# A change to a kernel

A Trainium2 kernel in raw Bass. Each change is traced through the code before it is run; then its result is given, and at the end why.

## The inputs

From the reference program:

~~~python
kernel_name = 'mk_cond_seq_d2_seqx_r8_f9d781'
~~~

The reference program's inputs, by name, type and shape:

~~~text
x: float32 [4, 256, 256]
pos_BxS: int32 [4, 256]
cond_2048: float32 [4, 256]
L0_cond_ln1_w: float32 [256]
L0_cond_ln1_tw: float32 [256, 256]
L0_cond_ln2_w: float32 [256]
L0_cond_ln2_tw: float32 [256, 256]
L0_cond_Wq: float32 [256, 256]
L0_cond_Wk: float32 [32, 256]
L0_cond_Wv: float32 [32, 256]
L0_cond_Wo: float32 [256, 256]
L0_cond_Wg: float32 [1024, 256]
L0_cond_Wu: float32 [1024, 256]
L0_cond_Wd: float32 [256, 1024]
L1_cond_W_ada: float32 [512, 256]
L1_cond_b_ada: float32 [512]
L1_cond_Wq: float32 [256, 256]
L1_cond_Wkd: float32 [64, 256]
L1_cond_Wku: float32 [64, 64]
L1_cond_Wvu: float32 [64, 64]
L1_cond_Wo: float32 [256, 256]
~~~

## The kernel

This version passes the check below. Parts that the changes do not touch are left out, as marked.

~~~python
from contextlib import ExitStack
import numpy as np
import concourse.bass as bass
from concourse import mybir
ALU = mybir.AluOpType
ACT = mybir.ActivationFunctionType
AX_X = mybir.AxisListType.X
F32 = mybir.dt.float32
F32R = mybir.dt.float32r
BF16 = mybir.dt.bfloat16
I32 = mybir.dt.int32
P = 128
B, S, C = 4, 256, 256
RING = 8
NT = B * S // P
HALVES = S // P
CF = C // P
H0, D0 = 8, 32
QK0 = (H0 + 1) * D0
INTER = 1024
NI = INTER // P
EPS0 = 1e-6
H1, D1, G1 = 16, 16, 4
LATENT = 64
KV1 = G1 * D1
EPS1 = 1e-5
BLOCK, WINDOW, GLOBAL_EVERY = 128, 32, 64
MASKED = -1e30
QUERIES = [(0, 128), (128, 176), (176, 256)]
KEYS = [
# ... lines 31 to 35 left out
KCOL = [0, 128, 128 + 37]
WIDE = 162
TWO_PI = 2.0 * np.pi
ROUND = 1.5 * 2.0 ** 23
# ... lines 40 to 42 left out
PI_SAFE = 3.1415925
def masked(q, k):
    return (abs(q - k) > WINDOW and k % GLOBAL_EVERY != 0) or k // BLOCK > q // BLOCK
# ... lines 46 to 71 left out
def context_rows(layer):
    heads = [((2 * side + slot) * (2, 4)[layer] + k * (1, 2)[layer]) for side in range(2) for k in range(2) for slot in range(2)]
    width = (D0, 2 * D1)[layer]
    return np.concatenate([np.arange(width) + h * (D0, D1)[layer] for h in heads])
def build_two_blocks(nc, d, out):
    with ExitStack() as ctx:
        def sb(name, shape, dt=F32):
            return ctx.enter_context(nc.sbuf_tensor(name, shape, dt))
        def sem(name):
            return ctx.enter_context(nc.semaphore(name))
        bank = [ctx.enter_context(nc.psum_tensor(f"bank{i}", [P, 512], F32)) for i in range(8)]
        ident = sb("ident", [P, P])
# ... lines 84 to 141 left out
        w_o1 = early[:, 7424:7424 + CF * C].rearrange("p (f o) -> p f o", f=CF)
# ... lines 143 to 145 left out
        ctxs = sb("ctxs", [P, 2, C])
        ctxT = sb("ctxT", [P, 2, S])
# ... lines 148 to 186 left out
        wo_done = sem("wo_done"); x1_done = sem("x1_done")
# ... lines 188 to 194 left out
        q1_turned = sem("q1_turned"); qT1_first = sem("qT1_first"); qT1_second = sem("qT1_second")
        k_ones = sem("k_ones"); v1_filled = sem("v1_filled"); k_zeros = sem("k_zeros"); sums_copied = sem("sums_copied"); tok_done = sem("tok_done")
        S_UNITS = [8, 12]
        ST_UNITS = 8
        def s_unit(layer, b, u):
            return (0 if layer == 0 else B * S_UNITS[0]) + b * S_UNITS[layer] + u
        def st_unit(layer, b, i):
            return layer * B * ST_UNITS + b * ST_UNITS + i
        def turn(layer, b):
            return layer * B + b
        def rows_moved(n):
            return 16 * (n // 2 + 1) if n < B else 16 * (B // 2 + 2 * ((n - B) // 2 + 1))
        BANK_S, BANK_ST, BANK_PV, BANK_CT, BANK_MISC = (0, 1), (2, 3), (4, 5), 6, 7
        SLOTS = B * ST_UNITS
        PV_LAG = 2
        AT_TURN_MAX, AT_COPY_MAX = 4 - ST_UNITS, 5 - ST_UNITS
        AT_SUMS, AT_TOK, AT_NORM = (7, 11), (8, 12), (9, 13)
        AT_TURN, AT_CTXT, AT_OUT, AT_RESIDUAL, AT_SQUARES, AT_SECOND = 14, 15, 16, 17, 18, 19
        AT_COND2, AT_VECTORS = 21, 22
        AT_SCALE_XN, AT_TURN_XN, AT_H_HI, AT_H_LO = (23, 23, 28, 28), (24, 25, 29, 30), (25, 26, 30, 31), (26, 27, 31, 32)
        def ready(slot, slots):
            return [t for t, at in enumerate(slots) if at == slot]
        def due(slot, offset):
            b, rest = divmod(slot - offset, ST_UNITS)
            return [b] if rest == 0 and 0 <= b < B else []
        EARLY = ({6: 2, 7: 6}, {4: 4, 5: 4, 6: 4})
        FIRST = (4, 4)
        LEAD, PACE = (13, 14), (2, 4)
        def early_units(layer, t):
            first = sum(n for at, n in EARLY[layer].items() if at < t)
            return range(first, first + EARLY[layer].get(t, 0))
        def score_units(layer, slot):
            per = S_UNITS[layer]
            upto = lambda n: min(B * per, (n + LEAD[layer]) * per // ST_UNITS, per + FIRST[layer] + PACE[layer] * (n + 1))
            return [divmod(g, per) for g in range(upto(slot - 1) if slot >= 0 else per, upto(slot))]
        BANK_XN = (0, 1, 0, 1, 6, 7, 6, 7)
        VECTOR_COPIES = 2
        K_COPIES = [(6, 7), (8, 9), (10, 11)] + [()] * 5
# ... lines 233 to 235 left out
        def _(sp):
            def load(dst, name, done, pat=None, **kw):
                src = d[name]
                sp.dma_start(dst, src.rearrange(pat, **kw) if pat else src).then_inc(done, 16)
            load(cond_t[:], "cond_t", ld_cond, "(f p) b -> p f b", p=P)
            load(ln_w[:], "ln_w", ld_cond)
            load(tw1, "tw1", ld_cond, "(f p) o -> p f o", p=P)
            for b in range(B):
                sp.dma_start(hT[:, :, b * S:(b + 1) * S], d["x_t"].rearrange("(f p) t -> p f t", p=P)[:, :, b * S:(b + 1) * S]).then_inc(ld_xt[b], 16)
                if b == 0:
                    load(w_qkv[:], "w_qkv", ld_qkv, "(f p) o -> p f o", p=P)
            load(w_o0[:], "w_o0", ld_wo0, "(f p) o -> p f o", p=P)
            load(rope_q1[:], "c_rope_q", ld_l1, "p h (a c) -> p h a c", a=3)
            load(rope_k1[:], "c_rope_k", ld_l1, "p h (a c) -> p h a c", a=3)
            load(w_kd, "w_kd", ld_l1, "(f p) o -> p f o", p=P)
            load(w_kv, "w_kv", ld_l1)
            load(w_q1, "w_q1", ld_l1, "(f p) o -> p f o", p=P)
            load(w_o1, "w_o1", ld_l1, "(f p) o -> p f o", p=P)
            sp.wait_ge(qkv_done, NT)
            load(tw2, "tw2", ld_cond2, "(f p) o -> p f o", p=P)
            load(w_ada, "w_ada", ld_cond2, "(f p) o -> p f o", p=P)
            for layer in range(2):
                for b in range(B):
                    sp.wait_ge(mt_copied, turn(layer, b) + 1)
                    rows = max_rows[:, turn(layer, b) % 2, :].bitcast(F32)
                    if layer == 0:
                        sp.dma_start(qT[3 * D0:3 * D0 + 2, b, :, :].bitcast(F32), rows[0:2 * H0, :]).then_inc(m_rows[b % 2], 16)
                        continue
                    for par in range(2):
                        at = 64 * par + 3 * D1
                        sp.dma_start(qT1[at:at + 2, b, :, :].bitcast(F32),
                                     rows[H1 * par:H1 * par + H1, :]).then_inc(m_rows[b % 2], 16)
            for b in range(B):
                sp.wait_ge(x1_done, turn(1, b) + 1)
                sp.dma_start(out.rearrange("b (h p) f -> b p h f", p=P)[b], x[:, 2 * b:2 * b + 2, :]).then_inc(stored, 16)
            sp.wait_ge(stored, 16 * B)
        @block.gpsimd
        def _(pool):
            pool.memset(minus_half[:], -0.5).then_inc(const_ready, 1)
            pool.memset(v0[:, :, D0:2 * D0], 1.0).then_inc(const_ready, 1)
            def rstd0(i):
                pool.wait_ge(meansq_done, i + 1)
                pool.tensor_tensor(rstd[:, 0, 4 * i:4 * i + 4], meansq[:, 0, 4 * i:4 * i + 4], minus_half[:, 0:4], ALU.pow).then_inc(rstd_done, 1)
            pool.wait_ge(const_ready, 2)
            rstd0(0)
            pool.wait_ge(ld_id, 48)
            pool.tensor_scalar(ident_r[:], ident[:], 1.0, 1.0, ALU.mult, ALU.mult).then_inc(const_ready, 1)
            for i in range(2):
                pool.tensor_scalar(k_parts[:, i, 3 * D0:4 * D0].rearrange("p (a c) -> p a c", a=2),
                                   ones2[:, :].unsqueeze(1).broadcast_to([P, 2, D1]), 1.0, 1.0,
                                   ALU.mult, ALU.mult).then_inc(k_ones, 1)
            def sum0(t):
                n = t % 2
                pool.wait_ge(rope_mul, t + 1)
                if t >= 2:
                    pool.wait_ge(lo_done, t - 1)
                    pool.wait_ge(hi_done, t - 1)
                pool.tensor_tensor(roped[:, n, :], rope_c[:, n, :], rope_s[:, n, :], ALU.add).then_inc(rope_add, 1)
            def lo0(t):
                n = t % 2
                pool.wait_ge(hi_done, t + 1)
                q = q0_parts[:, n]
                pool.tensor_tensor(q[:, :, 1, :], roped[:, n, 0:H0 * D0].rearrange("p (h c) -> p h c", h=H0), q[:, :, 0, :], ALU.subtract)
                pool.tensor_tensor(k_parts[:, n, 2 * D0:3 * D0], roped[:, n, H0 * D0:QK0], k_parts[:, n, 0:D0], ALU.subtract).then_inc(lo_done, 1)
# ... lines 300 to 305 left out
            lo0(NT - 1)
            pool.tensor_scalar(ident_b[:], ident[:], 1.0, 1.0, ALU.mult, ALU.mult).then_inc(const_ready, 1)
            pool.tensor_scalar(mask_b[:], mask_f, 1.0, 1.0, ALU.mult, ALU.mult).then_inc(const_ready, 1)
            chunks = [(d[("w_g", "w_u")[g]][f * P:(f + 1) * P, :], w_gu_hi[:, g, f, :], w_gu_lo[:, g, f, :])
# ... lines 310 to 312 left out
            def load_chunk(n):
                dst = stage[:, n % 2, :] if n < 2 * CF else stage[:, n % 2, :].rearrange("p (j o) -> p j o", o=C)
                pool.dma_start(dst, chunks[n][0]).then_inc(ld_mlp[n % 2], 16)
            def split_chunk(n):
                _, hi, lo = chunks[n]
                src = stage[:, n % 2, :] if n < 2 * CF else stage[:, n % 2, :].rearrange("p (j o) -> p j o", o=C)
                pool.wait_ge(ld_mlp[n % 2], 16 * (n // 2 + 1))
                pool.tensor_scalar(hi, src, 1.0, 1.0, ALU.mult, ALU.mult).then_inc(split_w, 1)
                pool.wait_ge(split_w, 2 * n + 1)
                pool.tensor_tensor(lo, src, hi, ALU.subtract).then_inc(split_w, 1)
                if n + 2 < len(chunks):
                    pool.wait_ge(split_w, 2 * n + 2)
                    load_chunk(n + 2)
# ... lines 326 to 332 left out
            def rstd1(t):
                pool.wait_ge(meansq_done, 3 + B + t)
                pool.tensor_tensor(rstd[:, 2, t:t + 1], meansq[:, 2, t:t + 1], minus_half[:, 0:1], ALU.pow).then_inc(rstd_done, 1)
            def around_v1(tiles):
                for tile in tiles:
                    pieces = tile[:, 0:4 * G1 * D1].rearrange("p (g a e) -> p g a e", g=G1, a=4)
                    pool.memset(pieces[:, :, 0:3:2, :], 0.0).then_inc(v1_filled, 1)
                    pool.memset(pieces[:, :, 3, :], 1.0).then_inc(v1_filled, 1)
                    pool.memset(tile[:, 4 * G1 * D1:], 0.0).then_inc(v1_filled, 1)
            def q1_sum(t):
                n = t % 2
                pool.wait_ge(q1mul, t + 1)
                if t >= 2:
                    pool.wait_ge(q1lo, t - 1)
                pool.tensor_tensor(roped[:, n, 0:C], rope_c[:, n, 0:C], rope_s[:, n, 0:C], ALU.add).then_inc(q1add, 1)
            def q1_lo(t):
                n = t % 2
                pool.wait_ge(q1hi, t + 1)
                q = q1_parts[:, n]
                pool.tensor_tensor(q[:, :, 1, :], roped[:, n, 0:C].rearrange("p (h c) -> p h c", h=H1), q[:, :, 0, :], ALU.subtract).then_inc(q1lo, 1)
# ... lines 353 to 362 left out
            def zero_rows(b, r):
                if b or r:
                    pool.wait_ge(k_zeros, 2 * b + r)
                pool.memset(kT1[b][64 * (1 - r):64 * (2 - r), :, r, :].bitcast(F32), 0.0).then_inc(k_zeros, 1)
# ... lines 367 to 386 left out
        def _(pe):
            def mm(o, l, r, start=True, stop=True):
                return pe.matmul(o, l, r, start=start, stop=stop, skip_group_check=True)
# ... lines 390 to 394 left out
            def project0(t):
                n = t % 2
                pe.wait_ge(hT_ready, t // 2 + 1)
                if t >= 2:
                    pe.wait_ge(rope_mul, t - 1)
                    pe.wait_ge(v0_done, t - 1)
                for k in range(CF):
                    last = mm(bank[n][:, 0:QK0 + D0], hT[:, k, t * P:(t + 1) * P], w_qkv[:, k, :], k == 0, k == CF - 1)
                last.then_inc(qkv_done, 1)
# ... lines 404 to 421 left out
            def scores(layer, b, u):
                unit = s_unit(layer, b, u)
                o = bank[BANK_S[unit % 2]]
                if u == 0 and layer == 0:
                    pe.wait_ge(qT_act, 2 * b + 2)
                    pe.wait_ge(qT_dve, 2 * b + 2)
                    pe.wait_ge(kT_done, 2 * b + 2)
                    if b == 0:
                        pe.wait_ge(rope_mul, NT)
                        pe.wait_ge(v0_done, NT)
                if u == 0 and layer == 1:
                    pe.wait_ge(qT1_first, 2 * b + 2)
                    pe.wait_ge(qT1_second, 2 * b + 2)
                    pe.wait_ge(kT1_act, 3 * b + 3)
                    pe.wait_ge(kT1_dve, 3 * b + 3)
                    pe.wait_ge(k_zeros, 2 * b + 2)
                    if b == 0:
                        pe.wait_ge(const_ready, 5)
                        pe.wait_ge(q1mul, 1)
                        pe.wait_ge(v1_done, B)
                        pe.wait_ge(kmul_done, B)
                if unit >= 2 and not (layer == 1 and b == 0 and u < 2):
                    pe.wait_ge(max_done, unit - 1)
                if layer == 0:
                    half, pair = divmod(u, 4)
                    for j in range(2):
                        last = mm(o[:, j * S:(j + 1) * S], qT[0:3 * D0, b, 2 * pair + j, half * P:(half + 1) * P],
                                  kT[0:3 * D0, b * S:(b + 1) * S])
                else:
                    if u < 4:
                        pairs, q0, kc, width, mc = (2 * u, 2 * u + 1), 0, 0, P, 0
                    else:
                        pairs, q0, kc, width, mc = (u - 4,), P, KCOL[1], WIDE, P
                    count = 2 * len(pairs)
                    og = o[:].rearrange("p (j c) -> p j c", j=count)[:, :, 0:width]
                    mm(og, ident_b[:], mask_b[:, mc:mc + width].unsqueeze(1).broadcast_to([P, count, width]), True, False)
                    for n, pair in enumerate(pairs):
                        last = mm(og[:, 2 * n:2 * n + 2, :], qT1[:, b, pair, q0:q0 + P], kT1[b][:, pair // 2, :, kc:kc + width], False, True)
                last.then_inc(s_done, 1)
            def turn_max(layer, b):
                n = turn(layer, b)
                pe.wait_ge(max_split, n + 1)
                if layer == 0 and b == 0:
                    pe.wait_ge(s_ready, 2)
                elif b == 0:
                    pe.wait_ge(x1_done, B)
                    pe.wait_ge(q1mul, 6)
                else:
                    pe.wait_ge(mt_copied, n)
                    if n - 2 > 0:
                        pe.wait_ge(x1_done, layer * B + max(0, b - 2))
                for half in range(HALVES):
                    m = 2 * (H0, H1)[layer]
                    last = mm(bank[BANK_MISC][0:m, half * P:(half + 1) * P], max_parts[:, n % 2, half, 0:m], ident_r[:])
                last.then_inc(mt_done, 1)
            def scores_t(layer, b, i):
                unit = st_unit(layer, b, i)
                o = bank[BANK_ST[unit % 2]]
                if i == 0:
                    pe.wait_ge(m_rows[b % 2], rows_moved(turn(layer, b)))
                    if b == 0:
                        pe.wait_ge((qT_act, qT1_first)[layer], NT)
                        pe.wait_ge((qT_dve, qT1_second)[layer], NT)
                        if layer == 0:
                            pe.wait_ge(kT_done, NT)
                        else:
                            pe.wait_ge(kT1_act, 3 * B)
                            pe.wait_ge(kT1_dve, 3 * B)
                if unit >= 2 and not (layer == 1 and b == 0 and i < 2):
                    pe.wait_ge(exp_done, unit - 1)
                side, second, slot = i // 4, i // 2 % 2, i % 2
                if layer == 0:
                    pair, kh = 2 * side + slot, second
                    last = mm(o[:], kT[0:3 * D0 + 2, b * S + kh * P:b * S + (kh + 1) * P],
                              qT[0:3 * D0 + 2, b, 2 * pair:2 * pair + 2, :])
                else:
                    g, par = 2 * side + slot, second
                    og = o[:].rearrange("p (j q) -> p j q", j=2)
                    mm(og, ident_b[:], mask_b[:, P + WIDE:].unsqueeze(1).broadcast_to([P, 2, S]), True, False)
                    for (q0, q1), kc in zip(QUERIES, KCOL):
                        last = mm(og[:, :, q0:q1], kT1[b][:, g, par, kc:kc + P], qT1[:, b, 2 * g:2 * g + 2, q0:q1], False, True)
                last.then_inc(st_done, 1)
            def pv(layer, b, i):
# ... lines 505 to 514 left out
                if layer == 0:
                    mm(o, v0[:, 2 * b + second, :], p.rearrange("p k s q -> p s k q"), second == 0, second == 1).then_inc(pv_done, 1)
                    return
                g = 2 * side + slot
# ... lines 519 to 522 left out
                last.then_inc(pv_done, 1)
            def turn_sums(layer, b, side):
                n = 2 * turn(layer, b) + side
                pe.wait_ge(sums_copied, n + 1)
                if side:
                    pe.wait_ge(ctx_done, n)
                elif n:
                    pe.wait_ge(ctxT_done, n // 2)
                for i in range(4):
                    last = pe.transpose(bank[BANK_CT][:, i * P:(i + 1) * P], sums_v[:, side, i * P:(i + 1) * P], ident[:])
                last.then_inc(tok_done, 1)
            def turn_ctx(layer, b):
                n = turn(layer, b)
                pe.wait_ge(ctx_done, 2 * n + 2)
                for side in range(2):
                    for half in range(HALVES):
                        last = pe.transpose(bank[BANK_CT][:, (2 * side + half) * P:(2 * side + half + 1) * P],
                                            ctxs[:, side, half * P:(half + 1) * P], ident[:])
                last.then_inc(ct_done, 1)
            def out_proj(layer, b):
                n = turn(layer, b)
                pe.wait_ge(ctxT_done, n + 1)
                pe.wait_ge(mt_copied, layer * B + min(b + 3, B))
                if n:
                    pe.wait_ge(x1_done, n)
                if layer == 0 and b == 0:
                    pe.wait_ge(ld_wo0, 16)
                w = w_o0 if layer == 0 else w_o1
                for half in range(HALVES):
                    for k in range(2):
                        last = mm(bank[BANK_MISC][:, half * C:(half + 1) * C], ctxT[:, k, half * P:(half + 1) * P], w[:, k, :], k == 0, k == 1)
                last.then_inc(wo_done, 1)
            def turn_xn(t):
                pe.wait_ge(xn_done, t + 1)
                if t == 0:
                    pe.wait_ge(s_ready, 8)
                if t == 4:
                    pe.wait_ge(ctxT_done, B)
                if t == 5:
                    pe.wait_ge(x1_done, B)
                if t in (2, 3, 6, 7):
                    pe.wait_ge(hlo_done, t - 1)
                for k in range(CF):
                    last = pe.transpose(bank[BANK_XN[t]][:, k * P:(k + 1) * P], xn[:, t % 2, k * P:(k + 1) * P], ident[:])
                last.then_inc(xnT_done, 1)
            def three(o, hi_l, lo_l, hi_r, lo_r, first, last):
                mm(o, hi_l, hi_r, first, False)
                mm(o, lo_l, hi_r, False, False)
                return mm(o, hi_l, lo_r, False, last)
            def gate_up(c, j):
# ... lines 573 to 576 left out
                if n == 0:
                    pe.wait_ge(split_w, 4 * CF)
                    pe.wait_ge(exp_done, B * ST_UNITS)
                if n >= 2:
                    pe.wait_ge(silu_done, n - 1)
# ... lines 582 to 596 left out
                    last = three(bank[4 + t % 2][:, 0:C], act_hi[:, j, ts], act_lo[:, j, ts], w_d_hi[:, j, :], w_d_lo[:, j, :], j == 0, j == NI - 1)
                last.then_inc(down_done, 1)
            def cond2():
                pe.wait_ge(ld_cond2, 32)
                pe.wait_ge(max_done, B * S_UNITS[0])
                for i, w in enumerate([(tw2, 0), (tw2, 1), (w_ada, 0), (w_ada, 1), (w_ada, 2), (w_ada, 3)]):
                    for k in range(CF):
                        last = mm(bank[BANK_S[0]][:, B * i:B * i + B], w[0][:, k, w[1] * P:(w[1] + 1) * P], cond_t[:, k, :], k == 0, k == CF - 1)
                last.then_inc(cond2_done, 1)
            def attention(layer):
                for b, u in score_units(layer, -1):
                    scores(layer, b, u)
                for slot in range(SLOTS + PV_LAG if layer == 0 else SLOTS + AT_OUT - ST_UNITS + 1):
                    if slot < SLOTS:
                        scores_t(layer, *divmod(slot, ST_UNITS))
                    for b, u in score_units(layer, slot):
                        scores(layer, b, u)
                    if slot % 2 == 1:
                        for unit in (slot - PV_LAG - 1, slot - PV_LAG):
                            if 0 <= unit < SLOTS:
                                pv(layer, *divmod(unit, ST_UNITS))
                    if layer == 0:
                        if slot == AT_COND2:
                            cond2()
                        for t in ready(slot, AT_TURN_XN):
                            turn_xn(t)
                    for b in due(slot, AT_TURN_MAX):
                        turn_max(layer, b)
                    for side in range(2):
                        for b in due(slot, AT_TOK[side]):
                            turn_sums(layer, b, side)
                    for b in due(slot, AT_TURN):
                        turn_ctx(layer, b)
                    for b in due(slot, AT_OUT):
                        out_proj(layer, b)
# ... lines 632 to 657 left out
            def turn_ln(t):
                pe.wait_ge(ln_done, t + 1)
                if t == 0:
                    pe.wait_ge(hlo_done, NT)
                if t >= 2:
                    pe.wait_ge(h1_done, 2 * (t - 1))
                for k in range(CF):
                    last = pe.transpose(bank[6 + t % 2][:, k * P:(k + 1) * P], xn[:, t % 2, k * P:(k + 1) * P], ident[:])
                last.then_inc(lnT_done, 1)
            def latent(c):
                pe.wait_ge(h1_done, 8 * (c + 1))
                if c == 0:
                    pe.wait_ge(silu_done, 2 * NI)
                for k in range(CF):
                    last = mm(bank[(0, 6)[c]][0:LATENT, :], w_kd[:, k, :], hT[:, k, c * 512:(c + 1) * 512], k == 0, k == 1)
                last.then_inc(c_done, 1)
# ... lines 674 to 696 left out
            def project_q1(t):
# ... lines 698 to 704 left out
                if t >= 3:
                    pe.wait_ge(q1mul, t - 1 if t < NT - 1 else t)
                for k in range(CF):
                    last = mm(bank[BANK_Q1[t]][:, 0:C], hT[:, k, t * P:(t + 1) * P], w_q1[:, k, :], k == 0, k == 1)
# ... lines 709 to 758 left out
                    turn_k1(2, 1)
                if t == 1:
                    turn_k1(2, 2)
                    turn_k1(3, 0)
                if t == 2:
                    turn_k1(3, 1)
                    turn_k1(3, 2)
                for u in early_units(1, t):
                    scores(1, 0, u)
                if t == 6:
                    turn_max(1, 0)
            attention(1)
        @block.scalar
        def _(act):
            act.dma_start(pos_i[:], d["pos"]).then_inc(ld_tab, 16)
            act.dma_start(inv_freq[:], d["c_inv_freq"]).then_inc(ld_tab, 16)
            for i in range(2):
                act.dma_start(x[:, 4 * i:4 * i + 4, :], d["x"].rearrange("b (h p) f -> p (b h) f", p=P)[:, 4 * i:4 * i + 4, :]).then_inc(ld_x[i], 16)
            act.dma_start(ident[:], d["c_ident"]).then_inc(ld_id, 16)
            act.dma_start(ones2[:], d["c_ones"]).then_inc(ld_id, 16)
            act.dma_start(mask_f, d["c_mask"]).then_inc(ld_id, 16)
            for t in range(NT):
                if t % 4 == 0:
                    act.wait_ge(ld_x[t // 4], 16)
                if t == TRIG_BEFORE:
# ... lines 784 to 788 left out
            def hi0(t):
                n = t % 2
                act.wait_ge(rope_add, t + 1)
                if t >= 2:
                    act.wait_ge(qk_turned, 3 * (t - 1))
                act.activation(q0_parts[:, n, :, 0:3:2, :], roped[:, n, 0:H0 * D0].rearrange("p (h c) -> p h c", h=H0)
                               .unsqueeze(2).broadcast_to([P, H0, 2, D0]), ACT.Copy)
                act.activation(k_parts[:, n, 0:2 * D0].rearrange("p (a c) -> p a c", a=2),
                               roped[:, n, H0 * D0:QK0].unsqueeze(1).broadcast_to([P, 2, D0]), ACT.Copy).then_inc(hi_done, 1)
            def value0(t):
                act.wait_ge(rope_mul, t + 1)
                if t % 4 == 0:
                    act.wait_ge(rstd_done, 1 + t // 4)
                act.activation(v0[:, t, 0:D0], bank[t % 2][:, QK0:QK0 + D0], ACT.Copy, scale=rstd[:, 0, t:t + 1]).then_inc(v0_done, 1)
            def qT0(t):
                act.wait_ge(qk_turned, 3 * t + 1)
                act.activation(qT[0:3 * D0, t // 2, 0:4, (t % 2) * P:(t % 2 + 1) * P],
                               bank[2 + 2 * (t % 2)][0:3 * D0, :].rearrange("p (h c) -> p h c", h=4), ACT.Copy).then_inc(qT_act, 1)
                act.wait_ge(qk_turned, 3 * t + 3)
                act.activation(kT[:, t * P:(t + 1) * P], bank[6][:, 0:P], ACT.Copy).then_inc(kT_done, 1)
            value0(0)
            for t in range(NT):
# ... lines 811 to 816 left out
            def exp(layer, b, i):
                unit = st_unit(layer, b, i)
                act.wait_ge(st_done, unit + 1)
                if unit == 0:
                    act.wait_ge(const_ready, 5)
                if unit >= RING:
                    act.wait_ge(pv_done, unit - RING + 1)
                act.activation(probs[:, unit % RING, :], bank[BANK_ST[unit % 2]][:], ACT.Exp,
                               scale=float((D0, D1)[layer]) ** -0.5).then_inc(exp_done, 1)
            def copy_sums(layer, b, side):
                n = 2 * turn(layer, b) + side
                act.wait_ge(pv_done, st_unit(layer, b, 4 * side + 3) + 1)
                if n >= 2:
                    act.wait_ge(tok_done, n - 1)
                act.activation(sums_v[:, side, :], bank[BANK_PV[side]][:], ACT.Copy).then_inc(sums_copied, 1)
            def copy_ctxT(layer, b):
                n = turn(layer, b)
                act.wait_ge(ct_done, n + 1)
                if n:
                    act.wait_ge(wo_done, n)
                act.activation(ctxT[:].rearrange("p k q -> p (k q)"), bank[BANK_CT][:], ACT.Copy).then_inc(ctxT_done, 1)
            def sumsq1(b):
                act.wait_ge(x1_done, b + 1)
                for t in (2 * b, 2 * b + 1):
                    act.wait_ge(sumsq_done, NT + t)
                    act.activation(squares, x[:, t, :], ACT.Square, accum_out=sumsq[:, 1, t:t + 1]).then_inc(sumsq_done, 1)
            def h_hi_part(t):
                act.wait_ge(xnT_done, t + 1)
                if t == 0:
                    act.wait_ge(s_ready, 8)
                for k in range(CF):
                    last = act.activation(h_hi[:, k, t * P:(t + 1) * P], bank[BANK_XN[t]][:, k * P:(k + 1) * P], ACT.Copy,
                                          scale=s2[:, k, t // 2:t // 2 + 1])
                last.then_inc(hhi_done, 1)
            def silu_part(c, j):
                n = c * NI + j
                act.wait_ge(gate_done, n + 1)
                if n >= 2:
                    act.wait_ge(prod_done, n - 1)
                act.activation(silu[:, n % 2, :], bank[n % 2][:], ACT.Silu).then_inc(silu_done, 1)
            def act_hi_part(c, j):
                n = c * NI + j
                act.wait_ge(prod_done, n + 1)
                act.activation(act_hi[:, j, c * 512:(c + 1) * 512], prod[:, n % 2, :], ACT.Copy).then_inc(acthi_done, 1)
            def attention(layer):
                for slot in range(SLOTS + (AT_SUMS[1], AT_CTXT)[layer] - ST_UNITS + 1):
                    if slot < SLOTS:
                        exp(layer, *divmod(slot, ST_UNITS))
                    for side in range(2):
                        for b in due(slot, AT_SUMS[side]):
                            copy_sums(layer, b, side)
                    for b in due(slot, AT_CTXT):
                        copy_ctxT(layer, b)
                    if layer == 0:
                        for b in due(slot, AT_SQUARES):
                            sumsq1(b)
                        for t in ready(slot, AT_H_HI):
                            h_hi_part(t)
# ... lines 875 to 896 left out
            def h1_part(t):
                act.wait_ge(lnT_done, t + 1)
                for k in range(CF):
                    act.activation(hT[:, k, t * P:(t + 1) * P], bank[6 + t % 2][:, k * P:(k + 1) * P], ACT.Identity,
                                   scale=s3[:, k, t // 2:t // 2 + 1], bias=shift3[:, k, t // 2:t // 2 + 1]).then_inc(h1_done, 1)
            def latent_copies(c):
                act.wait_ge(c_done, c + 1)
                src = bank[(0, 6)[c]][0:LATENT, :].rearrange("p (b s) -> p b s", b=2)
                dst = cT[:, 2 * c:2 * c + 2, :, :]
                for (tile, at, keys) in ((0, 0, slice(0, 128)), (1, 0, slice(0, 65, 64)), (1, 2, slice(96, 222)),
                                         (2, 0, slice(131, 256)), (2, 125, slice(0, 129, 64))):
                    width = len(range(keys.start, keys.stop, keys.step or 1))
                    act.activation(dst[:, :, tile, at:at + width], src[:, :, keys], ACT.Copy).then_inc(cT_done, 2)
            def values1(b):
                act.wait_ge(kv_done, b + 1)
                if b == 0:
                    act.wait_ge(actlo_done, 2 * NI)
                for c in range(3):
                    last = act.activation(v1[b][c][:, 0:4 * G1 * D1].rearrange("p (g a e) -> p g a e", g=G1, a=4)[:, :, 1, :], bank[1][:, c * P + KV1:(c + 1) * P].rearrange("p (g e) -> p g e", g=G1), ACT.Copy)
                last.then_inc(v1_done, 1)
            def k1_hi(b):
                act.wait_ge(kadd_done, b + 1)
                if b >= 2:
                    act.wait_ge(k1_turned, 3 * (b - 1))
                src = roped_k.rearrange("p c (g e) -> p (c g) e", g=G1).unsqueeze(2).broadcast_to([P, 3 * G1, 2, D1])
                act.activation(k1_parts[b % 2][:, :, :, 0:D1], src, ACT.Copy)
                act.activation(k1_parts[b % 2][:, :, :, D1:2 * D1], src, ACT.Copy).then_inc(khi_done, 1)
            def q1_hi(t):
                n = t % 2
                act.wait_ge(q1add, t + 1)
                if t >= 2:
                    act.wait_ge(q1_turned, 2 * (t - 1))
                elif t == 0:
                    act.wait_ge(up_done, 2 * NI)
                act.activation(q1_parts[:, n, :, 0:3:2, :], roped[:, n, 0:C].rearrange("p (h c) -> p h c", h=H1)
                               .unsqueeze(2).broadcast_to([P, H1, 2, D1]), ACT.Copy).then_inc(q1hi, 1)
            def qT1_copy(t):
                act.wait_ge(q1_turned, 2 * t + 1)
                act.activation(qT1[:, t // 2, 0:4, (t % 2) * P:(t % 2 + 1) * P],
                               bank[4][:].rearrange("p (h c) -> p h c", h=4), ACT.Copy).then_inc(qT1_first, 1)
                if t >= VECTOR_COPIES:
                    act.wait_ge(q1_turned, 2 * t + 2)
                    act.activation(qT1[:, t // 2, 4:8, (t % 2) * P:(t % 2 + 1) * P],
                                   bank[5][:].rearrange("p (h c) -> p h c", h=4), ACT.Copy).then_inc(qT1_second, 1)
            def kT1_copy(b, c):
                act.wait_ge(k1_turned, 3 * b + c + 1)
                src = bank[2 + (3 * b + c) % 2][0:64, :].rearrange("p (g k) -> p g k", g=G1)
                at = KCOL[1] + P - KCOL[2] if c == 2 else 0
                act.activation(kT1[b][0:64, :, 0, KCOL[c] + at:KCOL[c] + P], src[:, :, at:P], ACT.Copy).then_inc(kT1_act, 1)
            for t in range(4):
                h1_part(t)
# ... lines 948 to 966 left out
            q1_hi(1)
            for t in range(NT):
                qT1_copy(t)
                if t == 0:
                    values1(3)
                if t + 2 < NT:
                    q1_hi(t + 2)
                if t == 0:
                    k1_hi(3)
                for n in K_COPIES[t]:
                    kT1_copy(*divmod(n, 3))
            attention(1)
        @block.vector
        def _(dve):
            steps = [0]
            def step(ins):
                ins.then_inc(prep, 1)
                steps[0] += 1
                dve.wait_ge(prep, steps[0])
            dve.wait_ge(ld_tab, 32)
            step(dve.tensor_copy(pos_f[:], pos_i[:]))
            step(dve.tensor_tensor(ang, pos_f[:].unsqueeze(2).broadcast_to([P, NT, D0 // 2]),
                                   inv_freq[:].unsqueeze(1).broadcast_to([P, NT, D0 // 2]), ALU.mult))
            for i in range(2):
                step(dve.tensor_scalar(turns[:, i], ang, 1.0 / TWO_PI, 0.25 * i, ALU.mult, ALU.add))
# ... lines 992 to 1004 left out
            def scale_x(b):
                dve.wait_ge(ld_xt[b], 16)
                for f in range(CF):
                    last = dve.tensor_scalar(hT[:, f, b * S:(b + 1) * S], hT[:, f, b * S:(b + 1) * S], s1[:, f, b:b + 1], None, ALU.mult)
                last.then_inc(hT_ready, 1)
            def mean_square(i):
                dve.wait_ge(sumsq_done, 4 * i + 4)
                dve.tensor_scalar(meansq[:, 0, 4 * i:4 * i + 4], sumsq[:, 0, 4 * i:4 * i + 4], 1.0 / C, EPS0, ALU.mult, ALU.add).then_inc(meansq_done, 1)
            def tables(i):
                ts = slice(4 * i, 4 * i + 4)
                dve.wait_ge(rstd_done, 1 + i)
                dve.wait_ge(trig_done, 1)
                r = rstd[:, 0, ts].unsqueeze(2).broadcast_to([P, 4, D0 // 2])
                dve.tensor_tensor(cos0[:, ts], trig[:, 1, ts], r, ALU.mult).then_inc(table_ready, 1)
                dve.tensor_tensor(sin0[:, ts, 1, :], trig[:, 0, ts], r, ALU.mult).then_inc(table_ready, 1)
                dve.scalar_tensor_tensor(sin0[:, ts, 0, :], trig[:, 0, ts], -1.0, r, ALU.mult, ALU.mult).then_inc(table_ready, 1)
# ... lines 1021 to 1037 left out
            def qkT0(t):
                dve.wait_ge(qk_turned, 3 * t + 2)
                dve.tensor_copy(qT[0:3 * D0, t // 2, 4:8, (t % 2) * P:(t % 2 + 1) * P],
                                bank[3 + 2 * (t % 2)][0:3 * D0, :].rearrange("p (h c) -> p h c", h=4)).then_inc(qT_dve, 1)
            def row_max(layer, b, u):
                unit = s_unit(layer, b, u)
                n = turn(layer, b)
                dve.wait_ge(s_done, unit + 1)
                o = bank[BANK_S[unit % 2]]
                if u == 0 and n >= 2:
                    dve.wait_ge(max_split, n - 1)
                if layer == 0:
                    half, pair = divmod(u, 4)
                    dst, src = neg_max[:, n % 2, half * H0 + 2 * pair:half * H0 + 2 * pair + 2], o[:].rearrange("p (j c) -> p j c", j=2)
                else:
                    if u < 4:
                        dst, src = neg_max[:, n % 2, 4 * u:4 * u + 4], o[:].rearrange("p (j c) -> p j c", j=4)
                    else:
                        dst = neg_max[:, n % 2, H1 + 2 * (u - 4):H1 + 2 * (u - 4) + 2]
                        src = o[:].rearrange("p (j c) -> p j c", j=2)[:, :, 0:WIDE]
                dve.tensor_reduce(dst, src, AX_X, ALU.max, negate=True).then_inc(max_done, 1)
            def split_max(layer, b):
                n = turn(layer, b)
                h = (H0, H1)[layer]
                dve.wait_ge(max_done, s_unit(layer, b, S_UNITS[layer] - 1) + 1)
                if n >= 2:
                    dve.wait_ge(mt_done, n - 1)
                if layer == 0:
                    src = neg_max[:, n % 2, 0:2 * h].rearrange("p (s h) -> p s h", s=HALVES)
                    hi, lo = max_parts0[:, n % 2, :, 0], max_parts0[:, n % 2, :, 1]
                else:
                    src = neg_max[:, n % 2, 0:2 * h].rearrange("p (s m r) -> p s m r", s=HALVES, r=2)
                    hi, lo = max_parts1[:, n % 2, :, :, :, 0], max_parts1[:, n % 2, :, :, :, 1]
                dve.tensor_copy(hi, src).then_inc(max_hi, 1)
                dve.wait_ge(max_hi, n + 1)
                dve.tensor_tensor(lo, src, hi, ALU.subtract).then_inc(max_split, 1)
            def copy_max(layer, b):
                n = turn(layer, b)
                h = (H0, H1)[layer]
                dve.wait_ge(mt_done, n + 1)
                if n >= 2:
                    dve.wait_ge(m_rows[b % 2], rows_moved(n - 2))
                dve.tensor_copy(max_rows[0:2 * h, n % 2, :], bank[BANK_MISC][0:2 * h, 0:S]).then_inc(mt_copied, 1)
            def normalise(layer, b, side):
                n = 2 * turn(layer, b) + side
                dve.wait_ge(tok_done, n + 1)
                if n >= 2:
                    dve.wait_ge(ct_done, n // 2)
                part = bank[BANK_CT][:].rearrange("p (g r e) -> p g r e", g=8, e=D1)
                r = recip[:, side, :].rearrange("p (g r) -> p g r", r=2)
                dst = ctxs[:, side, :].rearrange("p (g r e) -> p g r e", g=8, e=D1)
                if layer == 0:
                    r = r[:, :, 0:1]
                    src = part[:, :, 2:3, 0]
                else:
                    src = part[:, :, 2:4, 0]
                dve.reciprocal(r, src).then_inc(recip_done, 1)
                dve.wait_ge(recip_done, n + 1)
                if layer == 0:
                    dve.tensor_tensor(dst.rearrange("p g r e -> p g (r e)"), part[:, :, 0:2, :].rearrange("p g r e -> p g (r e)"),
                                      r.broadcast_to([P, 8, D0]), ALU.mult).then_inc(ctx_done, 1)
                else:
                    dve.tensor_tensor(dst, part[:, :, 0:2, :], r.unsqueeze(3).broadcast_to([P, 8, 2, D1]), ALU.mult).then_inc(ctx_done, 1)
            def residual(layer, b):
                dve.wait_ge(wo_done, turn(layer, b) + 1)
                xb = x[:, 2 * b:2 * b + 2, :]
                dve.tensor_tensor(xb, bank[BANK_MISC][:].rearrange("p (h c) -> p h c", h=2), xb, ALU.add).then_inc(x1_done, 1)
            def cond_vectors():
                dve.wait_ge(cond2_done, 1)
                for f in range(CF):
                    cond = lambda i: bank[BANK_S[0]][:, B * i:B * i + B]
                    dve.tensor_scalar(s2[:, f, :], cond(f), 1.0, ln_w[:, CF + f:CF + f + 1], ALU.add, ALU.mult).then_inc(s_ready, 1)
                    dve.tensor_scalar(s3[:, f, :], cond(CF + f), ln_w[:, 2 * CF + f:2 * CF + f + 1], 1.0, ALU.add, ALU.add).then_inc(s_ready, 1)
                    dve.tensor_scalar(shift3[:, f, :], cond(2 * CF + f), ln_w[:, 3 * CF + f:3 * CF + f + 1], None, ALU.add).then_inc(s_ready, 1)
            def scale_xn(t):
                dve.wait_ge(rstd_done, 2 + t // 2 + 1)
                if t >= 2:
                    dve.wait_ge(xnT_done, t - 1)
                dve.tensor_scalar(xn[:, t % 2, :], x[:, t, :], rstd[:, 1, t:t + 1], None, ALU.mult).then_inc(xn_done, 1)
            def h_lo_part(t):
                dve.wait_ge(hhi_done, t + 1)
                sl = slice(t * P, (t + 1) * P)
                for k in range(CF):
                    last = dve.scalar_tensor_tensor(h_lo[:, k, sl], bank[BANK_XN[t]][:, k * P:(k + 1) * P], s2[:, k, t // 2:t // 2 + 1],
                                                    h_hi[:, k, sl], ALU.mult, ALU.subtract)
                last.then_inc(hlo_done, 1)
            def product(c, j):
                n = c * NI + j
                dve.wait_ge(up_done, n + 1)
                dve.wait_ge(silu_done, n + 1)
                if n >= 2:
                    dve.wait_ge(acthi_done, n - 1)
                    dve.wait_ge(actlo_done, n - 1)
                dve.tensor_tensor(prod[:, n % 2, :], bank[2 + n % 2][:], silu[:, n % 2, :], ALU.mult).then_inc(prod_done, 1)
            def act_lo_part(c, j):
                n = c * NI + j
                dve.wait_ge(acthi_done, n + 1)
                sl = slice(c * 512, (c + 1) * 512)
                dve.tensor_tensor(act_lo[:, j, sl], prod[:, n % 2, :], act_hi[:, j, sl], ALU.subtract).then_inc(actlo_done, 1)
            def residual2(t):
                dve.wait_ge(down_done, t + 1)
                dve.tensor_tensor(x[:, t, :], bank[4 + t % 2][:, 0:C], x[:, t, :], ALU.add).then_inc(x2_done, 1)
            def attention(layer):
                for b, u in score_units(layer, -1):
                    row_max(layer, b, u)
                for slot in range(SLOTS + PV_LAG if layer == 0 else SLOTS + AT_RESIDUAL - ST_UNITS + 1):
                    for b, u in score_units(layer, slot):
                        row_max(layer, b, u)
                        if u == S_UNITS[layer] - 1:
                            split_max(layer, b)
                    for b in due(slot, AT_COPY_MAX):
                        copy_max(layer, b)
                    for side in range(2):
                        for b in due(slot, AT_NORM[side]):
                            normalise(layer, b, side)
                    for b in due(slot, AT_RESIDUAL):
                        residual(layer, b)
                    if layer == 0:
                        for b in due(slot, AT_SECOND):
                            second_norm(b)
                        if slot == AT_VECTORS:
                            cond_vectors()
                        for t in ready(slot, AT_SCALE_XN):
                            scale_xn(t)
                        for t in ready(slot, AT_H_LO):
                            h_lo_part(t)
            def second_norm(b):
                dve.wait_ge(sumsq_done, NT + 2 * b + 2)
                dve.tensor_scalar(meansq[:, 1, 2 * b:2 * b + 2], sumsq[:, 1, 2 * b:2 * b + 2], 1.0 / C, EPS0, ALU.mult, ALU.add).then_inc(meansq_done, 1)
            rope0(0)
            mean_square(1)
# ... lines 1169 to 1209 left out
            def layer_norm(t):
                dve.wait_ge(x2_done, t + 1)
                dve.bn_stats(bn[:, t, :], x[:, t, :]).then_inc(bn_done, 1)
                dve.wait_ge(bn_done, t + 1)
                dve.bn_aggr(mean_var[:, t, :], bn[:, t, :]).then_inc(mv_done, 1)
                dve.wait_ge(mv_done, t + 1)
                dve.tensor_scalar(meansq[:, 2, t:t + 1], mean_var[:, t, 1:2], EPS1, None, ALU.add).then_inc(meansq_done, 1)
            def scale_ln(t):
                dve.wait_ge(rstd_done, 2 + B + t + 1)
                if t >= 2:
                    dve.wait_ge(lnT_done, t - 1)
                else:
                    dve.wait_ge(xnT_done, NT)
                dve.tensor_scalar(xn[:, t % 2, :], x[:, t, :], mean_var[:, t, 0:1], rstd[:, 2, t:t + 1], ALU.subtract, ALU.mult).then_inc(ln_done, 1)
# ... lines 1224 to 1232 left out
            def rope_k(b):
# ... lines 1234 to 1246 left out
                if b:
                    dve.wait_ge(klo_done, b)
                    dve.wait_ge(khi_done, b)
                dve.tensor_tensor(roped_k, rope_kc, rope_ks, ALU.add).then_inc(kadd_done, 1)
            def k1_lo(b):
                dve.wait_ge(khi_done, b + 1)
                src = roped_k.rearrange("p c (g e) -> p (c g) e", g=G1).unsqueeze(2).broadcast_to([P, 3 * G1, 2, D1])
                dst = k1_parts[b % 2]
                dve.tensor_tensor(dst[:, :, :, 2 * D1:3 * D1], src, dst[:, :, :, 0:D1], ALU.subtract).then_inc(klo_done, 1)
            def kT1_copy(b, c):
                dve.wait_ge(k1_turned, 3 * b + c + 1)
                src = bank[2 + (3 * b + c) % 2][64:P, :].rearrange("p (g k) -> p g k", g=G1)
                at = KCOL[1] + P - KCOL[2] if c == 2 else 0
                dve.tensor_copy(kT1[b][64:P, :, 1, KCOL[c] + at:KCOL[c] + P], src[:, :, at:P]).then_inc(kT1_dve, 1)
# ... lines 1261 to 1271 left out
            def qT1_copy(t):
                if t >= VECTOR_COPIES:
                    return
                dve.wait_ge(q1_turned, 2 * t + 2)
                dve.tensor_copy(qT1[:, t // 2, 4:8, (t % 2) * P:(t % 2 + 1) * P],
                                bank[5][:].rearrange("p (h c) -> p h c", h=4)).then_inc(qT1_second, 1)
# ... lines 1278 to 1313 left out
                if t == NT - 1:
                    copy_max(1, 0)
                qT1_copy(t)
                if t == 0:
                    rope_k(3)
                for n in K_COPIES[t]:
                    kT1_copy(*divmod(n, 3))
                for u in early_units(1, t):
                    row_max(1, 0, u)
                if t == 6:
                    split_max(1, 0)
            attention(1)
TRIG_BEFORE = 4
PREP_ARG = 11
def kernel(**inputs):
    import numpy as _np
    import concourse.bacc as _bacc
    from concourse import mybir as _mybir
    from concourse.bass_utils import run_bass_kernel_spmd as _run
    a = {k: _np.asarray(v) for k, v in inputs.items()}
    l0 = lambda n: a["L0_cond_" + n]
    l1 = lambda n: a["L1_cond_" + n]
    col = lambda v: v.reshape(-1, P).T
    laid = {
        "x": a["x"],
        "x_t": a["x"].reshape(B * S, C).T,
        "pos": a["pos_BxS"].reshape(NT, P).T,
        "cond_t": a["cond_2048"].T,
        "ln_w": _np.concatenate([col(l0("ln1_w")), col(l0("ln2_w")), col(l1("b_ada"))], axis=1),
        "tw1": l0("ln1_tw").T, "tw2": l0("ln2_tw").T, "w_ada": l1("W_ada").T,
        "w_qkv": _np.concatenate([l0("Wq"), l0("Wk"), l0("Wv")], axis=0).T,
        "w_o0": l0("Wo").T[context_rows(0)], "w_g": l0("Wg").T, "w_u": l0("Wu").T, "w_d": l0("Wd").T,
        "w_q1": l1("Wq").T, "w_kd": l1("Wkd").T,
        "w_kv": _np.concatenate([l1("Wku"), l1("Wvu")], axis=0).T,
        "w_o1": l1("Wo").T[context_rows(1)],
    }
    laid.update(shape_constants())
    nc = _bacc.Bacc("TRN2", target_bir_lowering=False, num_devices=1)
    arrays, dram = {}, {}
    for name, v in laid.items():
        v = _np.ascontiguousarray(v)
        arrays[f"in_{name}_dram"] = v
        dram[name] = nc.dram_tensor(f"in_{name}_dram", v.shape, _mybir.dt.from_np(v.dtype), kind="ExternalInput").ap()
    out = nc.dram_tensor("out_0_dram", (B, S, C), _mybir.dt.float32, kind="ExternalOutput").ap()
    build_two_blocks(nc, dram, out)
    r = _run(nc, [arrays], core_ids=[0])
    return r.results[0]["out_0_dram"]
~~~

## The check

Each version is built for the chip and then run in the instruction-level simulator with its race detector on. The run must end, and the outputs must be finite and agree with the reference within bounds. A version can fail by a data race, a semaphore race, a deadlock, NaN or inf, wrong values, a read of memory that it has not written, or a refusal by the build. The simulator fills memory that was never written with NaN and refuses most reads of bytes that still belong to an earlier tile.

## Change 1, to the kernel above

~~~diff
--- before.py
+++ after.py
@@ -265,10 +265,13 @@
                         at = 64 * par + 3 * D1
                         sp.dma_start(qT1[at:at + 2, b, :, :].bitcast(F32),
                                      rows[H1 * par:H1 * par + H1, :]).then_inc(m_rows[b % 2], 16)
-            for b in range(B):
+            for b in range(B - 1):
                 sp.wait_ge(x1_done, turn(1, b) + 1)
                 sp.dma_start(out.rearrange("b (h p) f -> b p h f", p=P)[b], x[:, 2 * b:2 * b + 2, :]).then_inc(stored, 16)
-            sp.wait_ge(stored, 16 * B)
+            for half in range(HALVES):
+                sp.wait_ge(x1_done, turn(1, B - 1) + 1 + half)
+                sp.dma_start(out[B - 1, half * P:(half + 1) * P, :], x[:, 2 * (B - 1) + half, :]).then_inc(stored, 16)
+            sp.wait_ge(stored, 16 * (B - 1 + HALVES))
         @block.gpsimd
         def _(pool):
             pool.memset(minus_half[:], -0.5).then_inc(const_ready, 1)
@@ -552,6 +555,24 @@
                     for k in range(2):
                         last = mm(bank[BANK_MISC][:, half * C:(half + 1) * C], ctxT[:, k, half * P:(half + 1) * P], w[:, k, :], k == 0, k == 1)
                 last.then_inc(wo_done, 1)
+            def turn_last_ctx(side):
+                n = turn(1, B - 1)
+                pe.wait_ge(ctx_done, 2 * n + 1 + side)
+                if side == 0:
+                    pe.wait_ge(max_done, B * (S_UNITS[0] + S_UNITS[1]))
+                for half in range(HALVES):
+                    last = pe.transpose(bank[BANK_S[side]][:, half * P:(half + 1) * P], ctxs[:, side, half * P:(half + 1) * P], ident[:])
+                last.then_inc(ct_done, 1)
+            def last_out_proj(side):
+                n = turn(1, B - 1)
+                pe.wait_ge(ctxT_done, n + 1 + side)
+                if side == 0:
+                    pe.wait_ge(x1_done, n)
+                for half in range(HALVES):
+                    last = mm(bank[BANK_MISC][:, half * C:(half + 1) * C], ctxT[:, side, half * P:(half + 1) * P], w_o1[:, side, :],
+                              side == 0 and half == 0, side == 1)
+                    if side:
+                        last.then_inc(wo_done, 1)
             def turn_xn(t):
                 pe.wait_ge(xn_done, t + 1)
                 if t == 0:
@@ -606,7 +627,7 @@
             def attention(layer):
                 for b, u in score_units(layer, -1):
                     scores(layer, b, u)
-                for slot in range(SLOTS + PV_LAG if layer == 0 else SLOTS + AT_OUT - ST_UNITS + 1):
+                for slot in range(SLOTS + PV_LAG):
                     if slot < SLOTS:
                         scores_t(layer, *divmod(slot, ST_UNITS))
                     for b, u in score_units(layer, slot):
@@ -768,6 +789,11 @@
                 if t == 6:
                     turn_max(1, 0)
             attention(1)
+            turn_last_ctx(0)
+            turn_sums(1, B - 1, 1)
+            last_out_proj(0)
+            turn_last_ctx(1)
+            last_out_proj(1)
         @block.scalar
         def _(act):
             act.dma_start(pos_i[:], d["pos"]).then_inc(ld_tab, 16)
@@ -835,6 +861,12 @@
                 if n:
                     act.wait_ge(wo_done, n)
                 act.activation(ctxT[:].rearrange("p k q -> p (k q)"), bank[BANK_CT][:], ACT.Copy).then_inc(ctxT_done, 1)
+            def copy_last_ctxT(side):
+                n = turn(1, B - 1)
+                act.wait_ge(ct_done, n + 1 + side)
+                if side == 0:
+                    act.wait_ge(wo_done, n)
+                act.activation(ctxT[:, side, :], bank[BANK_S[side]][:, 0:S], ACT.Copy).then_inc(ctxT_done, 1)
             def sumsq1(b):
                 act.wait_ge(x1_done, b + 1)
                 for t in (2 * b, 2 * b + 1):
@@ -859,7 +891,7 @@
                 act.wait_ge(prod_done, n + 1)
                 act.activation(act_hi[:, j, c * 512:(c + 1) * 512], prod[:, n % 2, :], ACT.Copy).then_inc(acthi_done, 1)
             def attention(layer):
-                for slot in range(SLOTS + (AT_SUMS[1], AT_CTXT)[layer] - ST_UNITS + 1):
+                for slot in range(SLOTS + AT_SUMS[1] - ST_UNITS + 1):
                     if slot < SLOTS:
                         exp(layer, *divmod(slot, ST_UNITS))
                     for side in range(2):
@@ -976,6 +1008,8 @@
                 for n in K_COPIES[t]:
                     kT1_copy(*divmod(n, 3))
             attention(1)
+            copy_last_ctxT(0)
+            copy_last_ctxT(1)
         @block.vector
         def _(dve):
             steps = [0]
@@ -1102,6 +1136,10 @@
                 dve.wait_ge(wo_done, turn(layer, b) + 1)
                 xb = x[:, 2 * b:2 * b + 2, :]
                 dve.tensor_tensor(xb, bank[BANK_MISC][:].rearrange("p (h c) -> p h c", h=2), xb, ALU.add).then_inc(x1_done, 1)
+            def last_residual(half):
+                dve.wait_ge(wo_done, turn(1, B - 1) + 1 + half)
+                xh = x[:, 2 * (B - 1) + half, :]
+                dve.tensor_tensor(xh, bank[BANK_MISC][:, half * C:(half + 1) * C], xh, ALU.add).then_inc(x1_done, 1)
             def cond_vectors():
                 dve.wait_ge(cond2_done, 1)
                 for f in range(CF):
@@ -1140,7 +1178,7 @@
             def attention(layer):
                 for b, u in score_units(layer, -1):
                     row_max(layer, b, u)
-                for slot in range(SLOTS + PV_LAG if layer == 0 else SLOTS + AT_RESIDUAL - ST_UNITS + 1):
+                for slot in range(SLOTS + PV_LAG):
                     for b, u in score_units(layer, slot):
                         row_max(layer, b, u)
                         if u == S_UNITS[layer] - 1:
@@ -1323,6 +1361,9 @@
                 if t == 6:
                     split_max(1, 0)
             attention(1)
+            normalise(1, B - 1, 1)
+            for half in range(HALVES):
+                last_residual(half)
 TRIG_BEFORE = 4
 PREP_ARG = 11
 def kernel(**inputs):
~~~

### Trace

1. The diff, hunk by hunk.
   - SP: the last batch's store splits into two, on `x1_done` and `stored`.
   - PE: new `turn_last_ctx` (banks 0 and 1, `ctxs`, `ct_done`) and `last_out_proj` (bank 7, `ctxT`, `w_o1`, `wo_done`). The layer 1 loop shortens to 34 slots, followed by a five-call tail.
   - ACT: new `copy_last_ctxT` (banks 0 and 1, `ctxT`, `ctxT_done`). The layer 1 loop ends after `AT_SUMS[1]`, followed by two tail calls.
   - DVE: new `last_residual` (bank 7, `x`, `x1_done`). The loop shortens to 34 slots, followed by a tail of `normalise(1, 3, 1)` and two residuals.

2. What falls out of the loops? With `due`, batch 3 falls at slot 24 + offset.
   - PE: slots 0..33 keep `turn_sums(1,3,0)` (32), `out_proj(1,2)` (32) and the last `pv` units 30 and 31 (33). They drop `turn_sums(1,3,1)` (36), `turn_ctx(1,3)` (38) and `out_proj(1,3)` (40). The tail replaces all three.
   - ACT: the range is 32+11-8+1 = 36, so `copy_sums(1,3,1)` at 35 stays and `copy_ctxT(1,3)` at 39 goes.
   - DVE: `normalise(1,3,0)` and `residual(1,2)`, both at 33, stay. `normalise(1,3,1)` at 37 and `residual(1,3)` at 41 go.
   - Layer 0 ranges evaluate to the same numbers as before. Nothing is lost or doubled.

3. Does the first new transpose have its data and its bank? `turn_last_ctx(0)` has n = 7 and waits `ctx_done` >= 15. `normalise(1,3,0)` has n = 14; it needs `tok_done` 15 and `ct_done` 7, and brings `ctx_done` to 15. `turn_ctx(1,2)` at slot 30 makes `ct_done` 7. Bank 0 was last read by row maxima; `pe.wait_ge(max_done, B * (S_UNITS[0] + S_UNITS[1]))` is 4 x 20 = 80, exactly the 32 + 48 increments. That wait covers bank 1 as well.

4. Could the ACT copy overwrite `ctxT` under a reader? `copy_last_ctxT(0)` waits `ct_done` 8 and `wo_done` 7. The latter is `out_proj(1,2)`, the last reader of both halves. It writes `ctxT[:, 0, :]` from 256 columns of bank 0, the same layout that the four-transposes form gave for k = 0. `ctxT_done` becomes 8. Side 1 uses `ct_done` 9, bank 1, `ctxT[:, 1, :]` and `ctxT_done` 9. While ACT reads bank 0, PE works in banks 6, 7 or 1, so these reads have no bank in common with PE's writes.

5. Does the tail deadlock? PE goes `turn_last_ctx(0)`, then `turn_sums(1,3,1)`: n = 15, waits `sums_copied` 16 (ACT slot 35, which precedes the ACT tail) and `ctx_done` 15. It brings `tok_done` to 16. `copy_sums` itself needs `pv_done` 64 and `tok_done` 14, both already issued by PE. Then `last_out_proj(0)` waits `ctxT_done` 8 and `x1_done` 7; the latter comes from `residual(1,2)`, which needs only `wo_done` 7. DVE's `normalise(1,3,1)` waits `tok_done` 16 and `ct_done` 7, and makes `ctx_done` 16. `turn_last_ctx(1)` then passes, ACT makes 9, and `last_out_proj(1)` passes. No cycle exists.

6. Is bank 6 safe in `turn_sums(1,3,1)`? Its previous reader was `normalise(1,3,0)`, and `ctx_done` 15 covers it. `normalise(1,3,1)` then reads bank 6 while PE has moved on to bank 7. The write of `ctxs[:, 1, :]` follows the reads by `turn_ctx(1,2)` through `ct_done` 7. Ordered.

7. Are the split accumulation flags right? The issue order into bank 7 is:
   - side 0 half 0: start True, columns 0:256;
   - side 0 half 1: start False, columns 256:512;
   - side 1 halves 0 and 1: start False, stop True.

   By the Trainium skill's PSUM page, the first clears the written bits of the whole 2 KiB bank over all four quadrants. Half 1 therefore finds clear bits and overwrites. Side 1 finds set bits and adds. Each half gets k = 0 plus k = 1, so the values are correct.

8. Was the dropped `mt_copied` wait needed? `out_proj(1,2)` already waited `layer * B + min(b + 3, B)` = 8, all turns, on the same queue. The earlier residual's read of bank 7 is covered by `x1_done` 7.

9. What does the split completion allow? In `last_out_proj(1)` both trips run `last.then_inc(wo_done, 1)`: half 0 takes `wo_done` from 7 to 8, half 1 to 9. Between the two matmuls PE has no wait. DVE's `last_residual(0)` waits `wo_done` >= 7 + 1 + 0 = 8, and then reads `bank[BANK_MISC][:, 0:256]`. At that moment the half 1 matmul, writing `bank[BANK_MISC][:, 256:512]`, is next on PE or running.

10. Does anything separate that read from that write? The bytes are disjoint: columns 0:256 against 256:512. The bank is the same, bank 7, and both accesses span partitions 0..127, hence all four quadrants. The Trainium skill's PSUM page says that a TensorE write and a VectorE read in one bank and quadrant collide even at disjoint columns, and that the guard must be by bank and quadrant. The only edge into DVE's read is half 0's increment. Half 1's increment to 9 is awaited only by `last_residual(1)`, after the read. PE does not wait on `x1_done` 8 before half 1. Hence the two accesses are unordered in both directions.

11. Might DVE always be late enough? PE issues half 1 directly behind half 0, and DVE is released by half 0's completion, which is when half 1 streams its 256 columns. The schedule itself invites overlap, and no semaphore excludes it. The old `residual(1,3)` waited for the single increment after all matmuls, so this exposure is new. The printed code also keeps whole banks apart elsewhere: `value0` waits `rope_mul` before ACT reads the columns next to those of the rope.

12. Remaining places. `last_residual(1)` waits 9, after both matmuls, and is clean. On SP, `x1_done` reaches 4 + 3 + 2 = 9; the waits 8 and 9 match, one DVE increment per half. `x[:, 6 + half, :]` and `out[3, half * P:(half + 1) * P, :]` are both 128 x 256. `stored` totals 16 x 5 = 80 and is waited on only at its total. The new operands are legal: transposes from SBUF to PSUM, an ACT read of PSUM into SBUF, and one PSUM input on DVE. The left-out lines (`pv`, layer 0's tail) do not decide any of this.

13. Weighing. Counts, flags, data flow and stores close. One fault remains: the DVE read of bank 7 in `last_residual(0)` against PE's half 1 matmul into bank 7, same quadrants, with no ordering. It would be met at the very end of the kernel, as a PSUM bank conflict. The values would be right if the detector compared bytes only, which is the main remaining doubt. The forecast is a data race report.

Verdict before the run: it fails with a data race (chance of passing: 18 in 100).

### Result

The version failed with a data race.

~~~text
PsumBankConflict: PSUM bank conflict (core 0): DVE READ(bank7) and the earlier PE WRITE(bank7) both use PSUM bank 7, partitions 0-31, and nothing orders them: the earlier instruction is PE instruction #1272 and engine DVE is only synchronized with PE instructions through #1271.
Prior Instruction I-2186 :  PE Matmult out=[dt.float32@bank7_set+256:[[512, 128], [1, 256]]] in=[dt.float32@room_set+7680:[[8192, 128], [1, 256]], dt.float32@ctxT_set+384:[[512, 128], [1, 128]]] start_tensor_calc=False stop_tensor_calc=True tile_size=(128, 128) tile_position=(0, 0)  update:S[wo_done]++1
Current Instruction I-3607 : DVE TensorTensor wait:S[wo_done]>=8 out=[dt.float32@x_set+1536:[[2048, 128], [1, 256]]] in=[dt.float32@bank7_set:[[512, 128], [1, 256]], dt.float32@x_set+1536:[[2048, 128], [1, 256]]] op=AluOpType.add  update:S[x1_done]++1
~~~

## Trying a fix

Steps 9 to 11 found this: I-3607 is `last_residual(0)` reading bank 7 at `wo_done` 8, and I-2186, PE #1272, is side 1's half 1 matmul at column 256. Giving half 1 bank 2, after `exp_done` 64, keeps both halves split.

~~~diff
--- before.py
+++ after.py
@@ -569,7 +569,8 @@
                 if side == 0:
                     pe.wait_ge(x1_done, n)
+                    pe.wait_ge(exp_done, 2 * SLOTS)
                 for half in range(HALVES):
-                    last = mm(bank[BANK_MISC][:, half * C:(half + 1) * C], ctxT[:, side, half * P:(half + 1) * P], w_o1[:, side, :],
-                              side == 0 and half == 0, side == 1)
+                    last = mm(bank[(BANK_MISC, BANK_ST[0])[half]][:, 0:C], ctxT[:, side, half * P:(half + 1) * P], w_o1[:, side, :],
+                              side == 0, side == 1)
                     if side:
                         last.then_inc(wo_done, 1)
@@ -1140,5 +1141,5 @@
                 dve.wait_ge(wo_done, turn(1, B - 1) + 1 + half)
                 xh = x[:, 2 * (B - 1) + half, :]
-                dve.tensor_tensor(xh, bank[BANK_MISC][:, half * C:(half + 1) * C], xh, ALU.add).then_inc(x1_done, 1)
+                dve.tensor_tensor(xh, bank[(BANK_MISC, BANK_ST[0])[half]][:, 0:C], xh, ALU.add).then_inc(x1_done, 1)
             def cond_vectors():
                 dve.wait_ge(cond2_done, 1)
~~~

At `wo_done` 8 only bank 2 still has a PE write to come, so the read of bank 7 is free of it. Bank 2's last reader is unit 62's `exp`; `exp_done` reaches 2 x 32 = 64 without needing the tail, so no cycle arises. Each bank opens its own group with `side == 0` and side 1 adds. The tail's other banks and counts appear ordered; a second hidden fault is the small remaining risk. Chance of passing: 92 in 100.

The patched version passed the check.

The pass confirms that half 1's bank was the fault. The patch cures it, keeps the change whole and gives up only bank 2; the patched version was not run on a chip. The added `exp_done` wait was not tested alone. By the printed order it brings no new ordering: ACT issues `copy_last_ctxT(0)` after its last `exp`, and PE already awaits that copy's `ctxT_done`.

## Why change 1 failed

The deciding rule is in the Trainium skill's PSUM page: guard by bank and quadrant, not by address. Before the change, the single increment after all of the projection's matmuls kept the residual out of the bank.

A run on a chip could go wrong too: the page measured TensorE writes against VectorE reads at disjoint columns of one bank and quadrant raising `PSUM_COLLISION`, with colliding readers mostly getting wrong data. This kernel on a chip: not run.

The trace in hindsight. The forecast was right, and steps 9 and 10 decided it. Step 4 is false in one phrase, "While ACT reads bank 0, PE works in banks 6, 7 or 1": `last_out_proj(0)` waits `ctxT_done` 8, which that read itself raises, so of the tail's calls only `turn_sums` in bank 6 can run beside it. Its conclusion holds. The first result settles step 13's doubt: between two engines in PSUM, the detector judges by bank and partitions, not bytes. The pass of the patched version showed no second fault behind the first.

To carry over. When one completion increment over a PSUM bank is split so that a consumer starts on the first part, check whether the producer still writes that same bank and quadrant for the next part; disjoint columns do not separate the two engines.
